# A change to a kernel

A Trainium2 kernel in raw Bass. Each change is traced through the code before it is run; then its result is given, and at the end why.

## The inputs

The reference program's inputs, by name, type and shape:

~~~text
x: float32 [4096, 256]
adj: float32 [4096, 4096]
L0_gnn_W: float32 [256, 256]
L0_gnn_b: float32 [256]
L1_gnn_weight: float32 [256, 256]
L2_gnn_weight: float32 [256, 256]
L2_gnn_bias: float32 [256]
~~~

## The kernel

This version passes the check below. Parts that the changes do not touch are left out, as marked.

~~~python
import concourse.bass as bass
from concourse import mybir
from contextlib import ExitStack
P = 128
F32 = mybir.dt.float32
F16 = mybir.dt.float16
BF16 = mybir.dt.bfloat16
F8 = mybir.dt.float8e4
U8 = mybir.dt.uint8
I32 = mybir.dt.int32
ALU = mybir.AluOpType
ACT = mybir.ActivationFunctionType
# ... lines 13 to 15 left out
ATTN_EPS = 1e-8
NORM_EPS = 1e-8
HEAD_EPS = 1e-12
PSC = 2.0 ** 13
GSC = 2.0 ** 10
VSC = 16.0
EXPONENT_BITS = 0x7F800000
EDGE = 1.875
# ... lines 24 to 32 left out
s_done exp_done p1_done hi1_done lo1_done pv1_done t_done p2_done hi2_done lo2_done pv2_done acc_added
group_out rden_ready rsc_ready x3_done bn3_done aggr3_done var3_ready rstd3_ready nm3_ready h3_done hi3_done lo3_done
piece_done3 acc_done3 epi_done3 out_stored_a out_stored_b""".split()
def since(eng, sem, count):
    if count > 0:
        eng.wait_ge(sem, count)
def gnn_kernel(nc, x, adj, w0, b0, w1, w2, bias2, out):
    N, D = x.shape
    NB = N // P
    C = D // P
    GB = 4
    NG = NB // GB
    GW = GB * P
# ... lines 46 to 50 left out
    at_dram = nc.dram_tensor("at_dram", (NG, P, NB * GW), F8, kind="Internal").ap()
    at_t = at_dram.rearrange("g p (t c) -> g p t c", c=GW)
    with ExitStack() as ctx:
        def sb(name, shape, dt):
            return ctx.enter_context(nc.sbuf_tensor(name, shape, dt))
        sem = {n: ctx.enter_context(nc.semaphore(n)) for n in SEMS}
# ... lines 57 to 60 left out
        c1_loaded = [ctx.enter_context(nc.semaphore(f"c1_loaded{i}")) for i in range(3)]
        c2_loaded = [ctx.enter_context(nc.semaphore(f"c2_loaded{i}")) for i in range(3)]
        a3_loaded = [ctx.enter_context(nc.semaphore(f"a3_loaded{i}")) for i in range(8)]
        xs = sb("xs", [P, NB, D], F32)
        val_hi0 = sb("val_hi0", [P, NB, D + 2], F16)
# ... lines 66 to 73 left out
        hnt = sb("hnt", [P, 2, C, N], F16)
        y0 = hnt[:, :, :, :].rearrange("p a c n -> p (a c n)").bitcast(F32).rearrange("p (t d) -> p t d", d=D)
        junk = [y0[:, NB - 4 + i, :].bitcast(BF16) for i in range(4)]
        ring = sb("ring", [P, 8 * N], BF16)
        bits = ring[:, :].bitcast(U8)
        edges = ring[:, :].bitcast(F8)
        slot = [edges[:, i * 2 * N:i * 2 * N + 8 * GW].rearrange("p (t c) -> p t c", c=GW) for i in range(8)]
        at = [edges[:, i * 4 * N:(i + 1) * 4 * N].rearrange("p (t c) -> p t c", c=GW) for i in range(4)]
        at_bits = [bits[:, i * 4 * N:(i + 1) * 4 * N].rearrange("p (t c) -> p t c", c=GW) for i in range(4)]
# ... lines 83 to 86 left out
        z_hi = [[z16[:, (4 * v + c) * GW:(4 * v + c + 1) * GW] for c in range(C)] for v in range(2)]
        z_lo = [[z16[:, (4 * v + 2 + c) * GW:(4 * v + 3 + c) * GW] for c in range(C)] for v in range(2)]
        chunk1 = [edges[:, i * 2048:(i + 1) * 2048].rearrange("p (b c) -> p b c", b=GB) for i in range(3)]
        chunk2 = [edges[:, (3 + i) * 2048:(4 + i) * 2048].rearrange("p (b c) -> p b c", b=GB) for i in range(3)]
        temps = ring[:, 3 * N:5 * N]
        p1 = [temps[:, i * 1024:(i + 1) * 1024].bitcast(F32) for i in range(2)]
        p2t = [temps[:, (2 + i) * 1024:(3 + i) * 1024].bitcast(F32) for i in range(2)]
        hi2 = [temps[:, 4096 + i * 512:4608 + i * 512].bitcast(F16) for i in range(2)]
        lo2 = [temps[:, 5120 + i * 512:5632 + i * 512].bitcast(F16) for i in range(2)]
# ... lines 96 to 99 left out
        e_t = [ring[:, 6 * N + i * 1024:6 * N + (i + 1) * 1024].bitcast(F32) for i in range(3)]
# ... lines 101 to 110 left out
        hi1 = [hs[:, i * 256:(i + 1) * 256].bitcast(F16) for i in range(2)]
        lo1 = [hs[:, (2 + i) * 256:(3 + i) * 256].bitcast(F16) for i in range(2)]
# ... lines 113 to 152 left out
        ps = ctx.enter_context(nc.psum_tensor("ps", [P, 8, 512], F32))
# ... lines 154 to 176 left out
        START1 = [i * NT1 / (NB - GB) for i in range(NB)]
        first_after = {q: min(i for i in range(NB) if START1[i] >= NB * (q - 1)) for q in range(2, NG)}
        ident_before = {q: min(i for i in range(NB) if START1[i] >= NB * (q - 2) + 8 * (groups1[q] // 2) - 24)
                        for q in range(3, NG)}
        def piece_count(q, r):
            return 2 * r + q + 1 if q < 2 else 4 * q + r + 1
        FIRST_LATE = NB - GB
        late_at = {"project1": {0: 28, 1: 29, 2: 30, 9: 31}, "transposes2": {2: 28, 3: 29, 6: 30, 11: 31},
                   "project2": {3: 28, 4: 29, 8: 30, 12: 31}, "transposes_n": {0: 27, 5: 28, 7: 29, 10: 30, 14: 31}}
        def ht_of(i):
            return ht[i % 2] if i < FIRST_LATE else ht_late[i % 2]
        late_banks = {}
        for n in range(NB):
            bank = 6
            for kind in ("transposes_n", "transposes2", "project2", "project1"):
                if n in late_at[kind]:
                    late_banks[kind, late_at[kind][n]] = bank
                    bank = 13 - bank
        def bank_1(i):
            return late_banks.get(("project1", i), 4)
        def bank_t(i):
            return late_banks.get(("transposes2", i), 5)
        def bank_2(i):
            return late_banks.get(("project2", i), 6)
        def bank_n(i):
            return late_banks.get(("transposes_n", i), 7)
        def s32_of(i):
# ... lines 204 to 213 stand in the diff
            return pairs.index((g, j // GB))
        def mirror_chunk_of(n):
            g, j = order[n]
            return mirror_pairs.index((g, j // GB))
        TAIL = 15
        def tail_at(n):
            g = order[n][0]
            length, a = NB - g * GB, n - opens[g]
            per = 1 if length > TAIL else 2 if length > GB else 3
            return range(a * per, min(TAIL, (a + 1) * per)) if g > 0 else range(0)
        def load_half(eng, h, quadrants):
            for a in quadrants:
                src = adj_q[h // 2, a, :, 2 * (h % 2):2 * (h % 2) + 2, :]
                eng.dma_start(stage[h % 4][32 * a:32 * a + 32, :, :], src).then_inc(half_loaded[h % 4], 16)
        def load_x(eng, i, quadrants):
            for a in quadrants:
                eng.dma_start(xs[32 * a:32 * a + 32, 8 * i:8 * i + 8, :],
                              x_q[a, :, 8 * i:8 * i + 8, :]).then_inc(x_loaded[i], 16)
        def store_at(eng, g, r):
            eng.dma_start(at_t[g, :, 8 * r:8 * r + 8, :],
                          at[g % 4][:, 8 * r:8 * r + 8, :]).then_inc(at_stored[g % 4], 16)
        def store_out(eng, done, k, n, quadrants):
            for a in quadrants:
                eng.dma_start(out_q[a, :, k:k + n, :], xs[32 * a:32 * a + 32, k:k + n, :]).then_inc(done, 16)
        block = ctx.enter_context(nc.Block())
        @block.sync
        def _(sp):
            wv = [wl.rearrange("(c p) d -> p c d", p=P) for wl in (w0, w1, w2)]
            sp.dma_start(w[:, 0, :, :], wv[0]).then_inc(sem["w_loaded"], 16)
            sp.dma_start(bias_bc, b0.partition_broadcast(P)).then_inc(sem["b_loaded"], 16)
# ... lines 244 to 253 left out
            for h in range(4, NH):
                sp.wait_ge(sem["tr_done"], 2 * (h - 4) + 2)
                load_half(sp, h, (0, 2, 1, 3))
                g, r = (h - 3) // 8 - 1, (h - 3) % 8
                if g >= 0 and r < 4:
                    store_at(sp, g, r)
            sp.wait_ge(sem["tr_done"], 4 * NB)
            for r in range(4):
                store_at(sp, NG - 1, r)
            sp.wait_ge(sem["y_saved"], NB)
            sp.dma_start(bias_bc, bias2.partition_broadcast(P)).then_inc(sem["bias_loaded"], 16)
            sp.wait_ge(at_stored[0], 128)
            sp.wait_ge(at_stored[1], 128)
            sp.wait_ge(sem["acc_done0"], (NG - 2) * GB)
            sp.wait_ge(sem["asum_done"], ASUMS * (NG - 2))
            sp.wait_ge(sem["dsum_done"], DSUMS * (NG - 2))
            before = {4: piece_count(1, 1), 5: piece_count(0, 3), 6: piece_count(1, 3)}
            for k in range(4 * (NG - 2)):
                g, r = k // 4, k % 4
                if k == 4:
                    sp.wait_ge(at_stored[2], 128)
                    sp.wait_ge(at_stored[3], 128)
                if k >= 4:
                    sp.wait_ge(sem["z_piece"], before[k] if k < 7 else piece_count(2 + (k - 7) // 4, (k - 7) % 4))
                sp.dma_start(slot1[k % 7], at_t[g, :, 8 * r:8 * r + 8, :]).then_inc(a1_loaded[k % 7], 16)
            def load_chunk(c):
# ... lines 280 to 290 stand in the diff
            load_chunk(1)
            sp.wait_ge(sem["z_piece"], piece_count(7, 2))
            load_chunk(2)
            load_mirror_chunk(0)
            load_mirror_chunk(1)
            load_mirror_chunk(2)
            sp.wait_ge(sem["z_piece"], piece_count(7, 3))
            sp.dma_start(slot3[0], at_t[0, :, 0:8, :]).then_inc(a3_loaded[0], 16)
            done2 = 3
            for c in range(3, len(pairs)):
                load_chunk(c)
                if done2 < len(mirror_pairs) and pairs[c][0] != pairs[c][1]:
                    load_mirror_chunk(done2)
                    done2 += 1
            for c in range(done2, len(mirror_pairs)):
                load_mirror_chunk(c)
            sp.wait_ge(sem["hnt_ready"], NB)
            sp.dma_start(slot3[1], at_t[0, :, 8:16, :]).then_inc(a3_loaded[1], 16)
            sp.wait_ge(sem["p2_done"], n_mirrored[NS])
            sp.dma_start(slot3[2], at_t[0, :, 16:24, :]).then_inc(a3_loaded[2], 16)
            sp.wait_ge(sem["p1_done"], NS - GB)
            sp.dma_start(slot3[3], at_t[0, :, 24:32, :]).then_inc(a3_loaded[3], 16)
            sp.wait_ge(sem["p1_done"], NS)
            sp.wait_ge(sem["t_done"], n_mirrored[NS])
            for k in range(4, 6):
                sp.dma_start(slot3[k], at_t[1, :, 8 * (k - 4):8 * (k - 3), :]).then_inc(a3_loaded[k], 16)
            sp.wait_ge(sem["lo1_done"], NS)
            sp.wait_ge(sem["pv2_done"], n_mirrored[NS])
# ... lines 319 to 335 left out
        def _(pool):
# ... lines 337 to 348 left out
            pool.memset(val_hi0[:, :, D:D + 1], 1.0).then_inc(sem["ones_set"], 1)
# ... lines 350 to 355 left out
            pool.affine_select(out=ident_t, in_=ident_t, compare_op=ALU.not_equal, fill=EDGE,
# ... lines 357 to 386 left out
            for g in range(NG - 1):
                pool.wait_ge(sem["dsum_done"], DSUMS * (g + 1))
                pool.wait_ge(sem["asum_done"], ASUMS * (g + 1))
                since(pool, sem["deg_added"], g)
# ... lines 391 to 435 left out
        def _(dve):
# ... lines 437 to 442 left out
            def stats0(t):
# ... lines 444 to 446 left out
                since(dve, sem["aggr0_done"], t - 1)
# ... lines 448 to 454 left out
            def shift0(i):
                dve.wait_ge(sem["rstd0_ready"], i + 1)
                since(dve, sem["h0_done"], (i - 1) * GB)
# ... lines 458 to 474 left out
            nc.vector.tensor_scalar(wsc, p2i[:, 0:1], VSC, None, ALU.mult).then_inc(sem["wsc_ready"], 1)
# ... lines 476 to 490 left out
            def low0(t):
                dve.wait_ge(sem["hi0_done"], t + 1)
                nc.vector.scalar_tensor_tensor(val_lo0[:, t, :], ps[:, 6 + t % 2, 0:D], wsc, val_hi0[:, t, 0:D],
                                               ALU.mult, ALU.subtract).then_inc(sem["lo0_done"], 1)
            def column_sums(g, i, width):
                dve.wait_ge(sem["tr_done"], 16 * g + (16 if width == GW else 12))
# ... lines 497 to 500 left out
            def saved0(k):
# ... lines 502 to 507 left out
                nc.vector.scalar_tensor_tensor(y0[:, k, :], bias_bc, ps[:, k % 8, D:D + 1], ps[:, k % 8, 0:D],
                                               ALU.mult, ALU.add)
                nc.vector.tensor_scalar(row[:, k:k + 1], ps[:, k % 8, D:D + 1], 1.0 / EDGE, None, ALU.mult).then_inc(sem["y_saved"], 1)
            for s in range(STEPS0):
# ... lines 512 to 519 left out
                if s in (22, 28):
                    column_sums(0, (s - 22) // 6, GW)
# ... lines 522 to 525 left out
            nc.vector.tensor_scalar(bias_bc, bias_bc, p2i[:, 0:1], VSC, ALU.mult, ALU.mult).then_inc(sem["scaled_w"], 1)
            for k in range(2):
# ... lines 528 to 530 left out
                column_sums(1, k, GW)
# ... lines 532 to 539 left out
            nc.vector.tensor_scalar(thr, p2i[:, 2:3], NORM_EPS * VSC, None, ALU.mult).then_inc(sem["thr_step"], 1)
            dve.wait_ge(sem["thr_step"], 1)
            nc.vector.tensor_tensor(thr, thr, thr, ALU.mult).then_inc(sem["thr_step"], 1)
            for l in (1, 2):
                nc.vector.tensor_scalar(w[:, l, :, :], w[:, l, :, :], p2i[:, l:l + 1], VSC,
                                        ALU.mult, ALU.mult).then_inc(sem["scaled_w"], 1)
            for k in range(10, NB):
# ... lines 547 to 557 left out
                if k % GB < DSUMS:
                    column_sums(k // GB - 1, k % GB, GW)
            dve.wait_ge(sem["tr_done"], 4 * NB)
            nc.vector.tensor_reduce(last_sum, at_bits[3][:, :, 3 * P:GW], AX.X, ALU.add).then_inc(sem["deg_step"], 1)
# ... lines 562 to 573 left out
            nc.vector.tensor_scalar(f0, f0, p2[:, 0:1], EDGE_BITS / EDGE / VSC, ALU.mult, ALU.mult).then_inc(sem["f0_ready"], 1)
            dve.wait_ge(sem["f0_ready"], 2)
            def stats1(i):
# ... lines 577 to 582 left out
                for b in range(n):
                    t = t0 + b
                    dve.wait_ge(sem["x1_done"], t + 1)
                    since(dve, sem["aggr1_done"], t - 1)
# ... lines 587 to 620 left out
            nc.vector.tensor_scalar(s1, dinv, p2[:, 1:2], 2.0 / EDGE / VSC, ALU.mult, ALU.mult).then_inc(sem["s1_ready"], 1)
# ... lines 622 to 628 left out
            nc.vector.scalar_tensor_tensor(f3, f3, 1.0 / EDGE / VSC, tmp, ALU.mult, ALU.mult).then_inc(sem["f3_ready"], 1)
            def z_low(q):
                for c in range(C):
                    dve.wait_ge(sem["zhi_done"], C * q + c + 1)
                    nc.vector.scalar_tensor_tensor(z_lo[q % 2][c], ps[:, 2 * (q % 2) + c, :], 0.5 / GSC, z_hi[q % 2][c],
                                                   ALU.mult, ALU.subtract).then_inc(sem["zlo_done"], 1)
            def hnt_low(i):
                k = tiles1[i]
                dve.wait_ge(sem["hnhi_ready"], i + 1)
                nc.vector.tensor_tensor(hnt[:, 1, :, k * P:(k + 1) * P], ps[:, bank_n(i), 0:D].rearrange("p (c i) -> p c i", c=C),
                                        hnt[:, 0, :, k * P:(k + 1) * P], ALU.subtract).then_inc(sem["hnt_ready"], 1)
# ... lines 640 to 654 left out
            def values2(i):
                k, u = tiles1[i], i % 2
                dve.wait_ge(sem["s2_ready"], i + 1)
                nc.vector.tensor_copy(val_hi0[:, k, 0:D], s32_of(i)).then_inc(sem["hi2_ready"], 1)
                dve.wait_ge(sem["sumsq_ready"], i + 1)
                nc.vector.tensor_tensor(ssm[u], ss[u], thr, ALU.max).then_inc(sem["ss_clamped"], 1)
                dve.wait_ge(sem["hi2_ready"], i + 1)
                nc.vector.tensor_tensor(val_lo0[:, k, :], s32_of(i), val_hi0[:, k, 0:D], ALU.subtract).then_inc(sem["val2_ready"], 1)
            def unit_rows(i):
                dve.wait_ge(sem["inv_ready"], i + 1)
                dve.wait_ge(sem["val2_ready"], i + 1)
                nc.vector.tensor_scalar(s32_of(i), s32_of(i), inv[i % 2], VSC, ALU.mult, ALU.mult).then_inc(sem["hn_ready"], 1)
            dve.wait_ge(sem["thr_step"], 2)
            z_low(0)
            z_low(1)
            for i in range(FIRST_LATE):
                for q in range(2, NG - 1):
                    if first_after[q] == i:
                        z_low(q)
                residual2(i)
                if i > 0:
                    hnt_low(i - 1)
                normalize2(i)
                values2(i)
                unit_rows(i)
            z_low(NG - 1)
            def weights(n):
                c, r = chunk_of(n), order[n][1] % GB
                if r == 0:
                    dve.wait_ge(c1_loaded[c % 3], 16 * (c // 3 + 1))
# ... lines 685 to 715 stand in the diff
                    dve.wait_ge(sem["acc_added"], m - NB + (g + 1) * GB)
                    nc.vector.tensor_tensor(acc[:, j, :], acc[:, j, :], ps[:, 7, 0:D + 1], ALU.add).then_inc(sem["acc_added"], 1)
# ... lines 718 to 727 stand in the diff
                k = g * GB + b
                if i == 0:
                    dve.wait_ge(sem["group_out"], (g + 1) * GB)
                    since(dve, sem["x3_done"], g * GB)
                    nc.vector.reciprocal(rden, acc[:, g * GB:(g + 1) * GB, D]).then_inc(sem["rden_ready"], 1)
                    dve.wait_ge(sem["rden_ready"], g + 1)
                    nc.vector.tensor_scalar(rsc, rden, p2[:, 2:3], 1.0 / VSC, ALU.mult, ALU.mult).then_inc(sem["rsc_ready"], 1)
                elif i <= 4:
                    dve.wait_ge(sem["rsc_ready"], g + 1)
                    dve.wait_ge(sem["x_biased"], NB)
                    nc.vector.scalar_tensor_tensor(xs[:, k, :], acc[:, k, 0:D], rsc[:, b:b + 1], xs[:, k, :],
                                                   ALU.mult, ALU.add).then_inc(sem["x3_done"], 1)
                elif i <= 8:
                    dve.wait_ge(sem["x3_done"], k + 1)
                    since(dve, sem["aggr3_done"], k - 1)
                    nc.vector.bn_stats(bn[b % 2], xs[:, k, :]).then_inc(sem["bn3_done"], 1)
                    dve.wait_ge(sem["bn3_done"], k + 1)
                    since(dve, sem["h3_done"], (g - 1) * GB)
                    nc.vector.bn_aggr(mv4[u][:, b, :], bn[b % 2]).then_inc(sem["aggr3_done"], 1)
                elif i == 9:
                    dve.wait_ge(sem["aggr3_done"], (g + 1) * GB)
                    nc.vector.tensor_scalar(ve4[u], mv4[u][:, :, 1], 1.0 / VSC ** 2, LN_EPS / VSC ** 2,
                                            ALU.mult, ALU.add).then_inc(sem["var3_ready"], 1)
                elif i == 10:
                    dve.wait_ge(sem["rstd3_ready"], g + 1)
                    nc.vector.scalar_tensor_tensor(nm4[u], mv4[u][:, :, 0], -1.0, rstd4[u],
                                                   ALU.mult, ALU.mult).then_inc(sem["nm3_ready"], 1)
                else:
                    b = i - 11
                    k = g * GB + b
                    dve.wait_ge(sem["hi3_done"], k + 1)
                    nc.vector.tensor_tensor(g_lo[:, k, :], xn[b % 2], g_hi[:, k, :],
                                            ALU.subtract).then_inc(sem["lo3_done"], 1)
            weights(0)
            weights_low(0)
            for n in range(NS):
                if n + 1 < NS:
                    weights(n + 1)
                if mirrored[n]:
# ... lines 767 to 773 stand in the diff
                if n - 1 in late_at["project1"]:
                    normalize2(late_at["project1"][n - 1])
                if n - 1 in late_at["project2"]:
                    unit_rows(late_at["project2"][n - 1])
                if n in late_at["project2"]:
                    values2(late_at["project2"][n])
                if n in late_at["project1"]:
                    residual2(late_at["project1"][n])
                if n + 1 in opens:
                    for b in range(GB):
                        group_sum(order[n][0], b)
                for i in tail_at(n):
                    group_tail(order[n][0] - 1, i)
                if n + 1 < NS and mirrored[n + 1]:
                    mirror_weights(n + 1)
            for i in range(tail_at(NS - 1)[-1] + 1, TAIL):
                group_tail(NG - 2, i)
            for i in range(TAIL):
                group_tail(NG - 1, i)
            dve.wait_ge(sem["f3_ready"], 1)
            for k in range(NB):
                dve.wait_ge(sem["acc_done3"], k + 1)
                nc.vector.scalar_tensor_tensor(xs[:, k, :], ps[:, 4 * (1 - k // GB % 2) + k % GB, 0:D], f3[:, k:k + 1],
                                               xs[:, k, :], ALU.mult, ALU.add).then_inc(sem["epi_done3"], 1)
        @block.scalar
        def _(act):
            def column_sum(g, t, width):
                act.wait_ge(sem["tr_done"], 16 * g + (16 if width == GW else 12))
# ... lines 802 to 804 left out
                since(act, sem["asum_done"], n - 3)
                nc.scalar.activation(junk[n % 4][:, 0:width], at_bits[g % 4][:, t, 0:width], ACT.Copy,
                                     accum_out=part[g % 2][:, t:t + 1]).then_inc(sem["asum_done"], 1)
            for s in range(STEPS0 + 1):
                if s < NB:
                    i, b = s // GB, s % GB
                    act.wait_ge(sem["nm0_ready"], 2 * (i + 1))
                    since(act, sem["tp0_done"], s - 1)
                    nc.scalar.activation(xn[s % 2], xs[:, s, :], ACT.Relu, bias=nm4[i % 2][:, b:b + 1],
                                         scale=rd4[i % 2][:, b:b + 1]).then_inc(sem["h0_done"], 1)
                if 1 <= s < NB + 1:
                    t = s - 1
                    act.wait_ge(sem["tp0_done"], t + 1)
                    since(act, sem["o0_done"], t - 1)
                    nc.scalar.activation(ht[t % 2], ps[:, 4 + t % 2, 0:D], ACT.Copy).then_inc(sem["ht0_ready"], 1)
                if 2 <= s < NB + 2:
# ... lines 821 to 824 left out
                    nc.scalar.activation(val_hi0[:, t, 0:D], ps[:, 6 + t % 2, 0:D], ACT.Copy,
                                         scale=wsc).then_inc(sem["hi0_done"], 1)
                if 17 <= s < 33:
                    column_sum(0, 8 + s - 17, GW)
                if s >= 33:
                    column_sum(0, 24 + 2 * (s - 33), GW)
                    column_sum(0, 25 + 2 * (s - 33), GW)
            for h in range(16, NH):
                if h == 20:
                    act.wait_ge(sem["scaled_w"], 3)
                    act.wait_ge(sem["o0_done"], NB)
                    nc.scalar.activation(w1_hi, w[:, 1, :, :], ACT.Copy).then_inc(sem["w1_high"], 1)
                g, i = h // 8 - 1, h % 8
                for t in range(8 + 3 * i, 11 + 3 * i):
                    column_sum(g, t, GW)
            for t in range(4 * DSUMS, NB):
                column_sum(NG - 1, t, 3 * P)
            for i, (t0, n) in enumerate(batches1):
                act.wait_ge(sem["nm1_ready"], i + 1)
                for b in range(n):
                    t = t0 + b
                    since(act, sem["g_ready"], t - 3)
                    nc.scalar.activation(h1[t % 4], xs[:, t, :], ACT.Relu, bias=nm4[i % 2][:, b:b + 1],
                                         scale=rd4[i % 2][:, b:b + 1]).then_inc(sem["h1_done"], 1)
                    act.wait_ge(sem["h1_done"], t + 1)
                    nc.scalar.activation(g_hi[:, t, :], h1[t % 4], ACT.Copy).then_inc(sem["hi1_ready"], 1)
            def z_high(q):
                for c in range(C):
# ... lines 853 to 855 left out
                    nc.scalar.activation(z_hi[q % 2][c], ps[:, 2 * (q % 2) + c, :], ACT.Copy,
                                         scale=0.5 / GSC).then_inc(sem["zhi_done"], 1)
            def hnt_high(i):
                k = tiles1[i]
                act.wait_ge(sem["tn_done"], i + 1)
                nc.scalar.activation(hnt[:, 0, :, k * P:(k + 1) * P], ps[:, bank_n(i), 0:D].rearrange("p (c i) -> p c i", c=C),
                                     ACT.Copy).then_inc(sem["hnhi_ready"], 1)
            act.wait_ge(sem["s1_ready"], 1)
            def relu_out1(i):
                act.wait_ge(sem["o1_done"], i + 1)
                since(act, sem["tp2_done"], i - 1)
                nc.scalar.activation(xn[i % 2], ps[:, bank_1(i), 0:D], ACT.Relu,
                                     scale=s1[:, tiles1[i]:tiles1[i] + 1]).then_inc(sem["relu1"], 1)
            def relu_rows2(i):
                act.wait_ge(sem["tp2_done"], i + 1)
                since(act, sem["o2_done"], i - 1)
                nc.scalar.activation(ht_of(i), ps[:, bank_t(i), 0:D], ACT.Relu).then_inc(sem["ht2_ready"], 1)
            def copy_out2(i):
                act.wait_ge(sem["o2_done"], i + 1)
                since(act, sem["tn_done"], i - 1)
                nc.scalar.activation(s32_of(i), ps[:, bank_2(i), 0:D], ACT.Copy).then_inc(sem["s2_ready"], 1)
                act.wait_ge(sem["s2_ready"], i + 1)
                nc.scalar.activation(ps[:, bank_2(i), 0:D], ps[:, bank_2(i), 0:D], ACT.Square,
                                     accum_out=ss[i % 2]).then_inc(sem["sumsq_ready"], 1)
            z_high(0)
            z_high(1)
            for i in range(FIRST_LATE):
                for q in range(2, NG - 1):
                    if first_after[q] == i:
                        z_high(q)
                relu_out1(i)
                if i > 0:
                    hnt_high(i - 1)
                relu_rows2(i)
                copy_out2(i)
            z_high(NG - 1)
            def exps(n):
                act.wait_ge(sem["s_done"], n + 1)
                if n >= 3:
# ... lines 895 to 910 stand in the diff
                since(act, sem["lo3_done"], k - 1)
                nc.scalar.activation(xn[k % 2], xs[:, k, :], ACT.Relu, bias=nm4[g % 2][:, b:b + 1],
                                     scale=rstd4[g % 2][:, b:b + 1]).then_inc(sem["h3_done"], 1)
                act.wait_ge(sem["h3_done"], k + 1)
                nc.scalar.activation(g_hi[:, k, :], xn[k % 2], ACT.Copy).then_inc(sem["hi3_done"], 1)
            exps(0)
            weights_high(0)
            exps(1)
            for n in range(NS):
                if n + 1 < NS:
                    weights_high(n + 1)
                if n in late_at["transposes_n"]:
                    hnt_high(late_at["transposes_n"][n])
                if n in late_at["transposes2"]:
                    relu_rows2(late_at["transposes2"][n])
                if n in late_at["project2"]:
                    copy_out2(late_at["project2"][n])
                if n in late_at["project1"]:
                    relu_out1(late_at["project1"][n])
                if n + 2 < NS:
                    exps(n + 2)
                for i in tail_at(n):
                    if 10 <= i < 14:
                        next_values((order[n][0] - 1) * GB + i - 10)
                if n + 1 < NS and mirrored[n + 1]:
                    mirror_high(n + 1)
            for i in range(max(10, tail_at(NS - 1)[-1] + 1), 14):
# ... lines 938 to 948 left out
        def _(pe):
            pe.wait_ge(sem["ident_f"], 1)
            pe.wait_ge(sem["w_loaded"], 16)
            def block0(k, t):
                lhs = at[k // GB % 4][:, t, (k % GB) * P:(k % GB + 1) * P]
                nc.tensor.matmul(ps[:, k % 8, 0:D + 1], lhs, val_hi0[:, t, 0:D + 1], start=(t == 0), stop=False)
                last = nc.tensor.matmul(ps[:, k % 8, 0:D], lhs, val_lo0[:, t, :], start=False, stop=(t == NB - 1))
                if t == NB - 1:
                    last.then_inc(sem["acc_done0"], 1)
            for s in range(max(NB + 1, len(early))):
                if s < NB:
                    pe.wait_ge(sem["h0_done"], s + 1)
                    since(pe, sem["ht0_ready"], s - 1)
                    for c in range(C):
                        last = nc.tensor.transpose(ps[:, 4 + s % 2, c * P:(c + 1) * P], xn[s % 2][:, c * P:(c + 1) * P], ident_f[:, :])
                    last.then_inc(sem["tp0_done"], 1)
                if 1 <= s < NB + 1:
                    t = s - 1
                    pe.wait_ge(sem["ht0_ready"], t + 1)
                    since(pe, sem["lo0_done"], t - 1)
                    for c in range(C):
                        last = nc.tensor.matmul(ps[:, 6 + t % 2, 0:D], ht[t % 2][:, c * P:(c + 1) * P], w[:, 0, c, :],
                                                start=(c == 0), stop=(c == C - 1))
                    last.then_inc(sem["o0_done"], 1)
# ... lines 973 to 978 left out
            for k in range(GB, NB):
                pe.wait_ge(sem["tr_done"], 4 * k + 4)
                pe.wait_ge(sem["lo0_done"], NB)
                since(pe, sem["y_saved"], k - 7)
                for t in range(NB):
                    block0(k, t)
            def aggregate(q, src, t):
                bank = 2 * (q % 2)
                for c in range(C):
                    nc.tensor.matmul(ps[:, bank + c, :], g_hi[:, t, c * P:(c + 1) * P], src, start=(t == 0), stop=False)
                    last = nc.tensor.matmul(ps[:, bank + c, :], g_lo[:, t, c * P:(c + 1) * P], src,
                                            start=False, stop=(t == NB - 1))
                if t % 8 == 7:
                    last.then_inc(sem["z_piece"], 1)
                return last
# ... lines 994 to 1005 left out
            def bank_free(n):
                if n is not None:
# ... lines 1008 to 1011 left out
                    since(pe, sem["p2_done"], n_mirrored[n + 1])
            def project1(i, n=None):
# ... lines 1014 to 1016 left out
                since(pe, sem["relu1"], i)
                bank_free(n)
                for c in range(C):
                    zh, zl = z_hi[q % 2][c][:, b * P:(b + 1) * P], z_lo[q % 2][c][:, b * P:(b + 1) * P]
                    nc.tensor.matmul(ps[:, bank_1(i), 0:D], zh, w1_hi[:, c, :], start=(c == 0), stop=False)
                    nc.tensor.matmul(ps[:, bank_1(i), 0:D], zh, w1_lo[:, c, :], start=False, stop=False)
                    last = nc.tensor.matmul(ps[:, bank_1(i), 0:D], zl, w1_hi[:, c, :], start=False, stop=(c == C - 1))
                last.then_inc(sem["o1_done"], 1)
            def transposes2(i, n=None):
                pe.wait_ge(sem["xn2_ready"], i + 1)
                since(pe, sem["ht2_ready"], i)
                bank_free(n)
                for c in range(C):
                    last = nc.tensor.transpose(ps[:, bank_t(i), c * P:(c + 1) * P], xn[i % 2][:, c * P:(c + 1) * P], ident_f[:, :])
                last.then_inc(sem["tp2_done"], 1)
            def project2(i, n=None):
                pe.wait_ge(sem["ht2_ready"], i + 1)
                since(pe, sem["sumsq_ready"], i)
                bank_free(n)
                for c in range(C):
                    last = nc.tensor.matmul(ps[:, bank_2(i), 0:D], ht_of(i)[:, c * P:(c + 1) * P], w[:, 2, c, :],
                                            start=(c == 0), stop=(c == C - 1))
                last.then_inc(sem["o2_done"], 1)
            def transposes_n(i, n=None):
                pe.wait_ge(sem["hn_ready"], i + 1)
                since(pe, sem["hnt_ready"], i)
                bank_free(n)
                for c in range(C):
                    last = nc.tensor.transpose(ps[:, bank_n(i), c * P:(c + 1) * P], s32_of(i)[:, c * P:(c + 1) * P], ident_f[:, :])
                last.then_inc(sem["tn_done"], 1)
# ... lines 1047 to 1049 left out
            for T in range(NT1):
                q, t = 2 + T // NB, T % NB
                k = T // 8
                if t == 0:
                    pe.wait_ge(sem["zlo_done"], C * (q - 1))
                if t % 8 == 0:
                    pe.wait_ge(a1_loaded[k % 7], 16 * (k // 7 + 1))
                    if t // 8 == groups1[q] // 2:
                        pe.wait_ge(sem["ident_added"], GB * (q + 1))
                aggregate(q, slot1[k % 7][:, t % 8, :], t)
                for i in range(FIRST_LATE):
                    if T == starts[i]:
                        project1(i)
                    if T == starts[i] + 8:
                        transposes_n(i)
                    if T == starts[i] + 3:
                        transposes2(i)
                    if T == starts[i] + 5:
                        project2(i)
            def block_sum(bank, lhs, v, t, start, stop):
                hi, lo, n = (g_hi, g_lo, D) if v else (val_hi0, val_lo0, D + 1)
                nc.tensor.matmul(ps[:, bank, 0:n], lhs, hi[:, t, 0:n], start=start, stop=False)
                return nc.tensor.matmul(ps[:, bank, 0:D], lhs, lo[:, t, :], start=False, stop=stop)
            position = {k: i for i, k in enumerate(tiles1)}
            def scores(n):
                g, j = order[n]
                since(pe, sem["exp_done"], n - 1)
# ... lines 1077 to 1086 stand in the diff
            def weighted(n):
                g, j = order[n]
                pe.wait_ge(sem["lo1_done"], n + 1)
                if g == 0:
# ... lines 1091 to 1102 stand in the diff
                    for kind, done in (("project1", "relu1"), ("transposes2", "ht2_ready"),
                                       ("project2", "val2_ready"), ("transposes_n", "hnt_ready")):
                        past = [i for m, i in late_at[kind].items() if m < n]
                        pe.wait_ge(sem[done], past[-1] + 1 if past else FIRST_LATE - 1)
            def mirror(n):
                m = n_mirrored[n]
# ... lines 1109 to 1126 stand in the diff
            for n in range(NS):
                if n in late_at["transposes_n"]:
                    transposes_n(late_at["transposes_n"][n], n)
                if n in late_at["transposes2"]:
                    transposes2(late_at["transposes2"][n], n)
                if n in late_at["project2"]:
                    project2(late_at["project2"][n], n)
                if n in late_at["project1"]:
                    project1(late_at["project1"][n], n)
                if n + 2 < NS:
                    scores(n + 2)
                weighted(n)
                if n + 1 < NS and mirrored[n + 1]:
                    mirror(n + 1)
                if mirrored[n]:
                    mirror_weighted(n)
            def layer3(g, b, t):
                k = 4 * g + t // 8
                last = block_sum(4 * (1 - g % 2) + b, slot3[k % 8][:, t % 8, b * P:(b + 1) * P], 1, t, t == 0, t == NB - 1)
                if t == NB - 1:
                    last.then_inc(sem["acc_done3"], 1)
# ... lines 1148 to 1154 stand in the diff
                if g >= 2:
                    pe.wait_ge(sem["epi_done3"], (g - 1) * GB)
                for r in range(4):
                    k = 4 * g + r
                    pe.wait_ge(a3_loaded[k % 8], 16 * (k // 8 + 1))
                    if r < 3:
                        for t in range(8 * r, 8 * r + 8):
                            if g == 0:
                                pe.wait_ge(sem["lo3_done"], t + 1)
                            for b in range(GB):
                                last = layer3(g, b, t)
                        last.then_inc(sem["piece_done3"], 1)
                    else:
                        for b in range(GB):
                            for t in range(8 * r, 8 * r + 8):
                                if g == 0:
                                    pe.wait_ge(sem["lo3_done"], t + 1)
                                last = layer3(g, b, t)
_INS = ['x', 'adj', 'L0_gnn_W', 'L0_gnn_b', 'L1_gnn_weight', 'L2_gnn_weight', 'L2_gnn_bias']
def kernel(**inputs):
    import numpy as _np
    import concourse.bacc as _bacc
    from concourse import mybir as _mybir
    from concourse.bass_utils import run_bass_kernel_spmd as _run
    nc = _bacc.Bacc("TRN2", target_bir_lowering=False, num_devices=1)
    arrays, args = {}, []
    for name in _INS:
# ... lines 1182 to 1188 left out
~~~

## The check

Each version is built for the chip and then run in the instruction-level simulator with its race detector on. The run must end, and the outputs must be finite and agree with the reference within bounds. A version can fail by a data race, a semaphore race, a deadlock, NaN or inf, wrong values, a read of memory that it has not written, or a refusal by the build. The simulator fills memory that was never written with NaN and refuses most reads of bytes that still belong to an earlier tile.

## Change 1, to the kernel above

~~~diff
--- before.py
+++ after.py
@@ -204,10 +204,18 @@
             return s32[i % 2] if i < FIRST_LATE - 1 else s32_late[i % 2]
         pairs = [(g, t) for g in range(NG) for t in range(g, NG)]
         mirror_pairs = [p for p in pairs if p[0] != p[1]]
-        order = [(g, j) for g in range(NG) for j in range(g * GB, NB)]
+        order = [(g, g * GB + j) for g in range(NG) for j in (0, 3, 1, 2) + tuple(range(GB, NB - g * GB))]
         NS = len(order)
-        mirrored = [j >= (g + 1) * GB for g, j in order]
+        outer = [j >= (g + 1) * GB for g, j in order]
+        inner = [g > 0 and j < (g + 1) * GB and j % GB < GB - 1 for g, j in order]
+        mirrored = [a or b for a, b in zip(outer, inner)]
         n_mirrored = [sum(mirrored[:n]) for n in range(NS + 1)]
+        n_outer = [sum(outer[:n]) for n in range(NS + 1)]
+        def first_block(n):
+            g, j = order[n]
+            return 0 if outer[n] or g == 0 else j % GB
+        def mirror_blocks(n):
+            return range(GB) if outer[n] else range(order[n][1] % GB + 1, GB)
         opens = [n for n in range(NS) if order[n][1] == order[n][0] * GB] + [NS]
         def chunk_of(n):
             g, j = order[n]
@@ -280,11 +288,14 @@
                 g, t = pairs[c]
                 if c >= 3:
                     sp.wait_ge(sem["p1_done"], GB * (c - 2))
+                    if 0 < pairs[c - 3][0] == pairs[c - 3][1]:
+                        sp.wait_ge(sem["p2_done"], n_mirrored[GB * (c - 2)])
                 sp.dma_start(chunk1[c % 3], at_t[g, :, t * GB:(t + 1) * GB, :]).then_inc(c1_loaded[c % 3], 16)
             def load_mirror_chunk(c):
                 g, t = mirror_pairs[c]
                 if c >= 3:
-                    sp.wait_ge(sem["p2_done"], GB * (c - 2))
+                    h, u = mirror_pairs[c - 3]
+                    sp.wait_ge(sem["p2_done"], n_mirrored[order.index((h, u * GB + GB - 1))] + 1)
                 sp.dma_start(chunk2[c % 3], at_t[t, :, g * GB:(g + 1) * GB, :]).then_inc(c2_loaded[c % 3], 16)
             sp.wait_ge(sem["z_piece"], piece_count(7, 1))
             load_chunk(0)
@@ -685,31 +696,41 @@
                 if n >= 2:
                     dve.wait_ge(sem["lo1_done"], n - 1)
                 dve.wait_ge(sem["exp_done"], n + 1)
-                nc.vector.scalar_tensor_tensor(p1[n % 2], chunk1[c % 3][:, r, :], EDGE * ATTN_EPS, e_t[n % 3],
+                k = first_block(n) * P
+                nc.vector.scalar_tensor_tensor(p1[n % 2][:, k:GW], chunk1[c % 3][:, r, k:GW], EDGE * ATTN_EPS, e_t[n % 3][:, k:GW],
                                                ALU.add, ALU.mult).then_inc(sem["p1_done"], 1)
             def weights_low(n):
                 dve.wait_ge(sem["hi1_done"], n + 1)
-                nc.vector.scalar_tensor_tensor(lo1[n % 2], p1[n % 2], PSC, hi1[n % 2],
+                k = first_block(n) * P
+                nc.vector.scalar_tensor_tensor(lo1[n % 2][:, k:GW], p1[n % 2][:, k:GW], PSC, hi1[n % 2][:, k:GW],
                                                ALU.mult, ALU.subtract).then_inc(sem["lo1_done"], 1)
             def mirror_weights(n):
-                m, c, r = n_mirrored[n], mirror_chunk_of(n), order[n][1] % GB
-                if r == 0:
-                    dve.wait_ge(c2_loaded[c % 3], 16 * (c // 3 + 1))
+                m, r = n_mirrored[n], order[n][1] % GB
+                if outer[n]:
+                    c = mirror_chunk_of(n)
+                    chunk = chunk2[c % 3]
+                    if r == 0:
+                        dve.wait_ge(c2_loaded[c % 3], 16 * (c // 3 + 1))
+                else:
+                    c = chunk_of(n)
+                    chunk = chunk1[c % 3]
+                    dve.wait_ge(c1_loaded[c % 3], 16 * (c // 3 + 1))
                 if m >= 2:
                     dve.wait_ge(sem["lo2_done"], m - 1)
                 dve.wait_ge(sem["t_done"], m + 1)
-                nc.vector.scalar_tensor_tensor(p2t[m % 2].rearrange("p (b i) -> p b i", i=P),
-                                               chunk2[c % 3][:, :, r * P:(r + 1) * P], EDGE * ATTN_EPS,
-                                               ps[:, 6, :].rearrange("p (b i) -> p b i", i=P),
+                b0 = mirror_blocks(n)[0]
+                nc.vector.scalar_tensor_tensor(p2t[m % 2][:, b0 * P:GW].rearrange("p (b i) -> p b i", i=P),
+                                               chunk[:, b0:GB, r * P:(r + 1) * P], EDGE * ATTN_EPS,
+                                               ps[:, 6, b0 * P:GW].rearrange("p (b i) -> p b i", i=P),
                                                ALU.add, ALU.mult).then_inc(sem["p2_done"], 1)
             def mirror_low(n):
-                m = n_mirrored[n]
+                m, k = n_mirrored[n], mirror_blocks(n)[0] * P
                 dve.wait_ge(sem["hi2_done"], m + 1)
-                nc.vector.scalar_tensor_tensor(lo2[m % 2], p2t[m % 2], PSC, hi2[m % 2],
+                nc.vector.scalar_tensor_tensor(lo2[m % 2][:, k:GW], p2t[m % 2][:, k:GW], PSC, hi2[m % 2][:, k:GW],
                                                ALU.mult, ALU.subtract).then_inc(sem["lo2_done"], 1)
             def add_mirror(n):
-                (g, j), m = order[n], n_mirrored[n]
-                dve.wait_ge(sem["pv2_done"], m + 1)
+                (g, j), m = order[n], n_outer[n]
+                dve.wait_ge(sem["pv2_done"], n_mirrored[n] + 1)
                 if g == 0:
                     nc.vector.tensor_copy(acc[:, j, :], ps[:, 7, 0:D + 1]).then_inc(sem["acc_added"], 1)
                 else:
@@ -718,10 +739,12 @@
             def group_sum(g, b):
                 k = g * GB + b
                 dve.wait_ge(sem["pv1_done"], opens[g + 1])
+                if g == NG - 1:
+                    dve.wait_ge(sem["pv2_done"], n_mirrored[NS])
                 if g == 0:
                     nc.vector.tensor_copy(acc[:, k, :], ps[:, b, 0:D + 1]).then_inc(sem["group_out"], 1)
                 else:
-                    dve.wait_ge(sem["acc_added"], n_mirrored[opens[g]])
+                    dve.wait_ge(sem["acc_added"], n_outer[opens[g]])
                     nc.vector.tensor_tensor(acc[:, k, :], acc[:, k, :], ps[:, b, 0:D + 1], ALU.add).then_inc(sem["group_out"], 1)
             def group_tail(g, i):
                 b, u = (i - 1) % GB, g % 2
@@ -767,7 +790,7 @@
                     mirror_low(n)
                 if n + 1 < NS:
                     weights_low(n + 1)
-                if n > 0 and mirrored[n - 1]:
+                if n > 0 and outer[n - 1]:
                     add_mirror(n - 1)
                 if n in late_at["transposes_n"]:
                     hnt_low(late_at["transposes_n"][n])
@@ -895,16 +918,19 @@
                     act.wait_ge(sem["p1_done"], n - 2)
                     if mirrored[n - 3]:
                         act.wait_ge(sem["t_done"], n_mirrored[n - 3] + 1)
-                nc.scalar.activation(e_t[n % 3], ps[:, 4 + n % 2, :], ACT.Exp, scale=1.0 / VSC ** 2).then_inc(sem["exp_done"], 1)
+                k = first_block(n) * P
+                nc.scalar.activation(e_t[n % 3][:, k:GW], ps[:, 4 + n % 2, k:GW], ACT.Exp, scale=1.0 / VSC ** 2).then_inc(sem["exp_done"], 1)
             def weights_high(n):
                 act.wait_ge(sem["p1_done"], n + 1)
                 since(act, sem["pv1_done"], n - 1)
-                nc.scalar.activation(hi1[n % 2], p1[n % 2], ACT.Copy, scale=PSC).then_inc(sem["hi1_done"], 1)
+                k = first_block(n) * P
+                nc.scalar.activation(hi1[n % 2][:, k:GW], p1[n % 2][:, k:GW], ACT.Copy, scale=PSC).then_inc(sem["hi1_done"], 1)
             def mirror_high(n):
                 m = n_mirrored[n]
                 act.wait_ge(sem["p2_done"], m + 1)
                 since(act, sem["pv2_done"], m - 1)
-                nc.scalar.activation(hi2[m % 2], p2t[m % 2], ACT.Copy, scale=PSC).then_inc(sem["hi2_done"], 1)
+                k = mirror_blocks(n)[0] * P
+                nc.scalar.activation(hi2[m % 2][:, k:GW], p2t[m % 2][:, k:GW], ACT.Copy, scale=PSC).then_inc(sem["hi2_done"], 1)
             def next_values(k):
                 g, b = k // GB, k % GB
                 act.wait_ge(sem["nm3_ready"], g + 1)
@@ -1077,10 +1103,11 @@
                 if g == 0:
                     pe.wait_ge(sem["hnt_ready"], max(position[t] for t in [j] + list(range(GB))) + 1)
                 passes = [(0, 0), (0, 1), (1, 0)]
+                k = first_block(n) * P
                 for c in range(C):
                     for a, b in passes:
-                        last = nc.tensor.matmul(ps[:, 4 + n % 2, :], hnt[:, a, c, j * P:(j + 1) * P],
-                                                hnt[:, b, c, g * GW:(g + 1) * GW],
+                        last = nc.tensor.matmul(ps[:, 4 + n % 2, k:GW], hnt[:, a, c, j * P:(j + 1) * P],
+                                                hnt[:, b, c, g * GW + k:(g + 1) * GW],
                                                 start=(c == 0 and (a, b) == (0, 0)),
                                                 stop=(c == C - 1 and (a, b) == (1, 0)))
                 last.then_inc(sem["s_done"], 1)
@@ -1091,12 +1118,12 @@
                     pe.wait_ge(sem["val2_ready"], position[j] + 1)
                 if n == 0:
                     pe.wait_ge(sem["zlo_done"], C * NG)
-                for b in range(GB):
+                for b in range(first_block(n), GB):
                     if j == g * GB and g > 0:
                         pe.wait_ge(sem["group_out"], (g - 1) * GB + b + 1)
                     block_sum(b, hi1[n % 2][:, b * P:(b + 1) * P], 0, j, j == g * GB, False)
                     last = nc.tensor.matmul(ps[:, b, 0:D + 1], lo1[n % 2][:, b * P:(b + 1) * P], val_hi0[:, j, 0:D + 1],
-                                            start=False, stop=(j == NB - 1))
+                                            start=False, stop=(j == NB - 1 if g < NG - 1 else n == NS - 1 and b == GB - 1))
                 last.then_inc(sem["pv1_done"], 1)
             def late_evicted(n):
                 if n <= max(late_at["transposes_n"]) + 1:
@@ -1109,18 +1136,20 @@
                 pe.wait_ge(sem["exp_done"], n + 1)
                 since(pe, sem["p2_done"], m)
                 late_evicted(n)
-                for b in range(GB):
+                for b in mirror_blocks(n):
                     last = nc.tensor.transpose(ps[:, 6, b * P:(b + 1) * P], e_t[n % 3][:, b * P:(b + 1) * P], ident_f[:, :])
                 last.then_inc(sem["t_done"], 1)
             def mirror_weighted(n):
-                g, m = order[n][0], n_mirrored[n]
+                (g, j), m = order[n], n_mirrored[n]
+                bank, blocks = (7, mirror_blocks(n)) if outer[n] else (j % GB, mirror_blocks(n))
                 pe.wait_ge(sem["lo2_done"], m + 1)
-                since(pe, sem["acc_added"], m)
-                late_evicted(n)
-                for b in range(GB):
-                    block_sum(7, hi2[m % 2][:, b * P:(b + 1) * P], 0, g * GB + b, b == 0, False)
-                    last = nc.tensor.matmul(ps[:, 7, 0:D + 1], lo2[m % 2][:, b * P:(b + 1) * P], val_hi0[:, g * GB + b, 0:D + 1],
-                                            start=False, stop=(b == GB - 1))
+                if outer[n]:
+                    since(pe, sem["acc_added"], n_outer[n])
+                    late_evicted(n)
+                for b in blocks:
+                    block_sum(bank, hi2[m % 2][:, b * P:(b + 1) * P], 0, g * GB + b, outer[n] and b == 0, False)
+                    last = nc.tensor.matmul(ps[:, bank, 0:D + 1], lo2[m % 2][:, b * P:(b + 1) * P], val_hi0[:, g * GB + b, 0:D + 1],
+                                            start=False, stop=(b == GB - 1 and (outer[n] or g == NG - 1)))
                 last.then_inc(sem["pv2_done"], 1)
             scores(0)
             scores(1)
@@ -1148,7 +1177,7 @@
                 return last
             pe.wait_ge(sem["exp_done"], NS)
             pe.wait_ge(sem["p2_done"], n_mirrored[NS])
-            pe.wait_ge(sem["acc_added"], n_mirrored[NS])
+            pe.wait_ge(sem["acc_added"], n_outer[NS])
             for g in range(NG):
                 if g == 1:
                     pe.wait_ge(sem["group_out"], NB)
~~~

### Trace

1. The hunks in order.
   - Tables: `order` visits offsets 0, 3, 1, 2 first in each group. `outer`, `inner`, `n_outer`, `first_block` and `mirror_blocks` are new, and `mirrored` becomes outer or inner.
   - Loads: `load_chunk` gains a `p2_done` wait; the `load_mirror_chunk` wait is recomputed.
   - DVE: `weights`, `weights_low`, `mirror_weights` and `mirror_low` use column slices; inner mirrors read `chunk1`; `add_mirror` and `group_sum` count by `n_outer`; `group_sum` gains a `pv2_done` wait for the last group; the loop adds only outers.
   - ACT: `exps`, `weights_high` and `mirror_high` are sliced.
   - PE: scores are sliced; `weighted` skips blocks and changes `stop`; `mirror` covers fewer blocks; `mirror_weighted` accumulates inner mirrors into bank `j % GB`; the final wait uses `n_outer`.

2. Sizes. Late tile indices end at 31 and `val_hi0` is indexed up to NB, so NB=32, GB=4, NG=8, GW=512. Then NS=32+28+...+4=144. Outers are 28+24+...+0=112, inners 7·3=21, so `n_mirrored[NS]`=133. `opens` tests `j == g*GB`. Offset 0 is still first in each group, so `opens` is 0, 32, 60, ..., 140, 144 as before.

3. Does the half-triangle give the full sum? For g>0, row tile r feeds targets b≥r directly. Its mirror feeds target r from tiles b>r. Target 0 gets direct r=0 and mirrors 1, 2, 3. Target 1 gets direct 0, 1 and mirrors 2, 3. Target 2 gets direct 0, 1, 2 and mirror 3. Target 3 gets direct 0 to 3. Each pair occurs once. The factor is `chunk[:, b0:GB, r * P:(r + 1) * P]`; in `chunk1` of a diagonal pair, partition is tile b and column is tile r. That is the layout outer mirrors take from `at_t[t, :, g*GB...]`. Group 0 has `first_block` 0 and no inners, so it is merely reordered.

4. Is any unwritten column read? Offset 2: scores, e_t, p1, hi1 and lo1 are written in 256:512, and `weighted` reads blocks 2, 3. `mirror` transposes block 3 alone, and p2t, hi2, lo2 are written and read in 384:512. Offset 0 uses blocks 1 to 3 from b0=1. Offset 3 uses 384:512 and has no mirror. For b0=3 the 3-D view has one block of 128, with chunk, PSUM and output alike. The instruction has one PSUM input and an SBUF output, which the Trainium skill's PSUM page allows for VectorE.

5. Accumulation flags. `start` fires at `j == g*GB`, where `first_block` is 0, so each of banks 0 to 3 is started with D+1 columns. Inner mirrors pass `outer[n] and b == 0`, False, so they add onto set bits. The skill's PSUM page says a matmul without `first_mm` adds where the bit is set; no other start touches banks 0 to 3 within the group. For g<7, j=31 is last and stops all four banks. For g=7 (n=140 to 143), bank 0 ends with `mirror_weighted(140)` b=3, stopped; bank 1 with `mirror_weighted(142)`, stopped; bank 2 with `mirror_weighted(143)`, stopped; bank 3 with `weighted(143)` b=3, stopped. No matmul into a bank follows its stop: `weighted(141)` writes only bank 3, and `weighted(142)` starts at bank 1.

6. Can `group_sum` read a bank before the inner mirrors finish? For g<7 the last inner is the fourth entry, and its `mirror_weighted` is issued before the fifth entry's `weighted`. TensorE matmuls complete in program order, per the skill's TensorE page, so `pv1_done` at `opens[g+1]` covers it. For g=7 nothing follows, and `dve.wait_ge(sem["pv2_done"], n_mirrored[NS])` covers it. Overwrites by the next group wait on `group_out` per bank, in `weighted`, ahead of its inner mirrors.

7. Chunk reuse. Chunk 8 is pair (1,1), n=32 to 35, and now is read by mirrors too. Loading chunk 11 into its slot waits `p1_done` 36 and `p2_done` `n_mirrored[36]`=28+3=31, which includes n=35. The last diagonal, chunk 35, has no successor chunk. `slot3[2]` waits `p2_done` 133, and later SP loads inherit that. Exact slot3 places are left out, but the chunks' bytes lie below 12288 in the ring, and the first two slot3 loads do not wait on chunk readers before or after the change.

8. Mirror chunk reuse: mirror chunk 7 is (1,2), taking the slot of chunk 4, (0,5), whose last j is 23 at n=23. The wait is `n_mirrored[23]+1`=20, the same as the old GB·5. For mirror chunk 10, slot of 7=(1,2): last j=11 at n=39, `n_mirrored`=28+3+3=34, wait 35. The old 32 would have been short; the new line counts the three inners.

9. Could SP's added wait deadlock? When chunk 11 is held for p2 of n=35, chunks 8 to 10 are loaded. `mirror_weights(35)` runs in DVE trip 34, which needs weights only to n=35. Mirror loads sit one ahead: c=10 brought mirror chunk 9, (1,4). Likewise chunk 33 waits for mirrors of chunk 30, with 31 and 32 already in. Mirror 27 at c=32 waits on chunk 29's mirrors. No cycle.

10. Trip at a group boundary, n=31. PE: scores(33), weighted(31), mirror(32), mirror_weighted(31). DVE: weights(32), mirror_low(31), weights_low(32), add_mirror(30), group_sum(0), mirror_weights(32). `group_sum(0)` needs `pv1_done` 32, from weighted(31), which needs lo1 from trip 30. `mirror(32)` needs exp 32 and p2 of mirror 31, issued in DVE trip 30. Then weighted(32) takes `group_out`. The chain moves forward.

11. Last trips. n=142: ACT runs mirror_high(143) after DVE's mirror_weights(143). n=143: DVE mirror_low(143), then `group_sum(7)`; PE mirror_weighted(143) needs only that lo2. Tail items 9 to 11 follow `group_sum`; ACT's next_values waits on DVE's item 10, and no PE instruction of these trips waits for it. This ends cleanly.

12. Bank 7 and acc. PE outer waits `acc_added` ≥ `n_outer[n]`; DVE adds outers once each, with `pv2_done` `n_mirrored[n]+1`. The retained `m - NB + (g+1)*GB` was written for an outer count and m is now that. Also, acc's previous add is ordered through PE's `acc_added` wait followed by `pv2_done`. The last outer is n=139, added in trip 140, giving 112 for layer 3's wait.

13. Buffer reuse with partial widths. e_t[n%3] waits p1 of n-3 and, if mirrored (inner included), its `t_done`. p2t waits `lo2_done` m-1, hi2 waits `pv2_done` m-1, lo2 follows hi2's wait, and bank 6 waits `p2_done` m. All index by the full mirrored count, consistent with one increment per inner or outer.

14. Late work in group 0 has n≤14, where `n_mirrored` equals its old values, so `bank_free` is unchanged in value. The visit 0, 3, 1, 2 in group 0: scores(0) waits `hnt_ready` for all of tiles 0 to 3, whose values were produced before, so `weighted` with j=3 does not stall. Lines 1008 to 1011 are partly left out and not needed further.

15. Weighing: no fault was found. The riskiest new access is the inner mirror's matmul into banks 0 to 2 at the end of group 7, closed by the new `pv2_done` wait in `group_sum`; next is the `chunk1` overwrite, closed by the `p2_done` wait in `load_chunk`. The forecast is a pass, with the remaining doubt in left-out slot3 placement.

Verdict before the run: it passes the check (chance of passing: 88 in 100).

### Result

The version passed the check. It also gave the right result on a Trainium2 chip.

## Why change 1 passed

A near version failed with a data race:

~~~text
RaceCondition: Single-core race (core 0)
READ(ring) without proper synchronization with prior op WRITE(ring) that updates c2_loaded1 to 64, but this READ only waited on c2_loaded1 >= 48. The prior op is SDMA packets on HWDGE queue of SP (qSPDynamicHW) engines 0,1,2,3,4,5,6,7,8,9,10,11,12,13,14,15 (#356 on engine 0).
Prior Instruction I-518 :  SP DMACopy wait:S[p2_done]>=32 out=[dt.float8e4@ring_set+8192:[[65536, 128], [1, 2048]]] in=[dt.float8e4@at_dram_set+10487808:[[16384, 128], [1, 2048]]] queue=qSPDynamicHW mode=Copy oob_is_err=True cce_op=AluOpType.bypass single_packet=False ant_dge_precooked=True  update:S[c2_loaded1]+=16
[cut]
~~~

From that version to this one:

~~~diff
--- before.py
+++ after.py
@@ -295,5 +295,6 @@
                 g, t = mirror_pairs[c]
                 if c >= 3:
-                    sp.wait_ge(sem["p2_done"], GB * (c - 2))
+                    h, u = mirror_pairs[c - 3]
+                    sp.wait_ge(sem["p2_done"], n_mirrored[order.index((h, u * GB + GB - 1))] + 1)
                 sp.dma_start(chunk2[c % 3], at_t[t, :, g * GB:(g + 1) * GB, :]).then_inc(c2_loaded[c % 3], 16)
             sp.wait_ge(sem["z_piece"], piece_count(7, 1))
~~~

The place where the near version broke is the reuse of a `chunk2` slot. Inner mirrors now also increment `p2_done`, so a fixed `GB` per mirror chunk no longer counts an earlier chunk's readers. The code decides it: the wait must cover the last `mirror_weights` of chunk c-3. `n_mirrored[order.index((h, u * GB + GB - 1))] + 1` does that.

The near version kept `GB * (c - 2)`. For c=10 that is 32, which matches `S[p2_done]>=32`. The destination `ring_set+8192` is `chunk2[1]` (4·2048), and the increment takes `c2_loaded1` to 64. The slot held mirror chunk 7, pair (1,2), whose reader waits for 16·(7//3+1)=48, as in the message. Group 0's outer mirrors and group 1's three inner mirrors give 28+3=31 before n=36, so 32 covers only j=8 at n=36. The reads for j=9, 10 and 11 (n=37 to 39) stay unordered; the racing read is likely one of these, since the cut message does not name it. The new line waits for 34+1=35.

The kernel before the change was safe with the old line because only outer tiles were mirrored: four `p2_done` per chunk, so chunks up to c-3 total `GB * (c - 2)`. The near version on a chip: not run.

The trace in hindsight. The forecast was right. Step 8 decided it: it computed 35 against the old 32 for mirror chunk 10 and said the old value "would have been short", which is the near version's fault. Step 15 nonetheless ranked the bank 0 to 2 accumulation and the `chunk1` overwrite as riskiest and left this wait out. One clause of step 7 does not hold for `slot3[1]`: SP issues that load after all of `load_chunk` and `load_mirror_chunk`, so it inherits their waits on chunk readers, up to `p1_done` 132 from chunk 35; only `slot3[0]` is loaded before any such wait. Step 7 rested on the left-out slot3 placement and step 14 partly on the left-out lines 1008 to 1011 of `bank_free`; the simulator pass reports no fault from the first, and the chip gave the right result.

To carry over. When a change makes new work increment a semaphore that also gates buffer reuse, recompute every wait on it from the index of the buffer's last reader, rather than from a fixed count per buffer.
